# Grouped graph convolution on head nodes, then convolutional message passing with gating

A Trainium2 kernel in raw Bass, and a series of changes to it. Each change is traced through the code, then its result is given.

A first block runs a small graph layer for five node groups over the first 25 nodes of every batch element and leaves the result in `xnew`. There `second`, `to_rows` and `aggregate` on the tensor engine, `slots`, `rows` and `fuse` on the vector engine and a ReLU on the scalar engine form a pipeline over groups through the eight banks of `ps`. A second block walks the B batch elements, alternating between two halves of `xrow`: normalisation, convolutions, similarity weights, message passing and a gated update. Its results are turned into rows in banks 4 to 7, added to `xrow` in the two halves of `ot`, and stored by the sync engine. Within a block, the order between engines comes from semaphore counts; in the second block most products use high and low half-precision parts.

## The inputs

The reference program's inputs, by name, type and shape:

~~~text
x: float32 [16, 1024, 256]
adj: float32 [16, 1024, 1024]
L0_gnn_W1: float32 [5, 256, 512]
L0_gnn_b1: float32 [5, 512]
L0_gnn_W2: float32 [5, 512, 256]
L0_gnn_b2: float32 [5, 256]
L0_gnn_fusion_w: float32 [5]
L1_gnn_w_se: float32 [3, 256]
L1_gnn_b_se: float32 [3]
L1_gnn_conv1_w: float32 [256, 256, 1]
L1_gnn_bn1_g: float32 [256]
L1_gnn_bn1_b: float32 [256]
L1_gnn_bn1_m: float32 [256]
L1_gnn_bn1_v: float32 [256]
L1_gnn_conv2_w: float32 [256, 256, 17]
L1_gnn_bn2_g: float32 [256]
L1_gnn_bn2_b: float32 [256]
L1_gnn_bn2_m: float32 [256]
L1_gnn_bn2_v: float32 [256]
L1_gnn_w_msg: float32 [256, 256]
L1_gnn_b_msg: float32 [256]
L1_gnn_w_ih: float32 [768, 512]
L1_gnn_b_ih: float32 [768]
L1_gnn_w_hh: float32 [768, 256]
L1_gnn_b_hh: float32 [768]
~~~

## The kernel

This version passes the check below. Parts that the changes do not touch are left out, as marked.

~~~python
from contextlib import ExitStack
import concourse.bass as bass
from concourse import mybir
F32 = mybir.dt.float32
F16 = mybir.dt.float16
BF16 = mybir.dt.bfloat16
ALU = mybir.AluOpType
ACT = mybir.ActivationFunctionType
AX = mybir.AxisListType
P = 128
HALF = 512
WSCALE = 16.0
ASCALE = 256.0
EPS = 1e-5
NODES = 25
GROUPS = [list(range(25)), list(range(9)), [0, 9, 10, 11, 12, 13, 14],
          [6, 7, 8, 12, 13, 14], [3, 4, 5, 9, 10, 11]]
RUN = [(min(g), max(g) - min(g) + 1) for g in GROUPS]
NG = len(GROUPS)
SLOT = 32
PER = P // SLOT
PAIRS = [(0, 0), (0, 1), (1, 0), (1, 1), (0, 2), (2, 0)]
def wait(engine, sem, value):
    if isinstance(value, int) and value <= 0:
        return
    engine.wait_ge(sem, value)
def build(nc, x, adj_t, adj_head, l0_w1, l0_w2, l0_b1, l0_b2, fusion_w, masks, eye_d, weights, cols_d, row_d, out):
    B, N, D = x.shape
    HID = l0_w1.shape[-1]
    C = D // P
    HC = HID // P
    T = N // P
    H = N // HALF
    Q = B // PER
    TAPS = 17
    PAD = TAPS // 2
    MW = D + 3
    OFF_CONV1 = 0
    OFF_MSG = OFF_CONV1 + C * D
    OFF_CONV2 = OFF_MSG + C * MW
    OFF_IH = OFF_CONV2 + C * TAPS * D
    OFF_HH = OFF_IH + 2 * C * 3 * D
    NW = OFF_HH + C * 3 * D
    WCHUNK = 1024
    NCHUNK = -(-NW // WCHUNK)
    assert weights.shape[1] == NW and H == 2 and C == 2 and T == 8
    with ExitStack() as ctx:
        def sem(name):
            return ctx.enter_context(nc.semaphore(name))
        def keep(name, shape, dt):
            return ctx.enter_context(nc.sbuf_tensor(name, shape, dt))
        w_hi = keep("w_hi", [P, NW], F16)
        w_lo = keep("w_lo", [P, NW], F16)
        w_raw = keep("w_raw", [P, 2, WCHUNK], F32)
        eye = keep("eye", [P, P], F32)
        eye_b = keep("eye_b", [P, P], BF16)
        cols = keep("cols", [P, 28], F32)
# ... lines 58 to 63 left out
        ps = ctx.enter_context(nc.psum_tensor("ps", [P, 8, HALF], F32))
        xnew = nc.dram_tensor("xnew", [B, NODES, D], F32).ap()
# ... lines 66 to 86 left out
        pe_s2 = sem("pe_s2")
        s2_ready = sem("s2_ready")
        pe_agg2 = sem("pe_agg2")
        act_chain = sem("act_chain")
# ... lines 91 to 104 left out
        with ExitStack() as l0:
            def sb(name, shape, dt=F32):
                return l0.enter_context(nc.sbuf_tensor(name, shape, dt))
            x0 = sb("x0", [P, Q, D])
            h0 = sb("h0", [P, Q, D])
            A = sb("A", [P, Q, P])
            AM = sb("AM", [P, NG, Q, P])
            NT = sb("NT", [P, NG, Q, P])
# ... lines 113 to 138 left out
            with nc.Block() as block:
                @block.sync
                def _(sp):
                    sp.dma_start(mask[:], masks[:, 0:NG * P].rearrange("p (g n) -> p g n", g=NG)).then_inc(l0_small, 16)
                    sp.dma_start(rowmask[:], masks[:, NG * P:]).then_inc(l0_small, 16)
                    sp.dma_start(eye[:], eye_d).then_inc(l0_small, 16)
                    sp.dma_start(cols[:], cols_d).then_inc(l0_small, 16)
                    sp.dma_start(row_b[:], row_d.partition_broadcast(P)).then_inc(l0_small, 16)
                    sp.dma_start(fus[:], fusion_w.partition_broadcast(P)).then_inc(l0_small, 16)
                    sp.dma_start(b1[:], l0_b1.rearrange("p (g h) -> p g h", g=NG)).then_inc(l0_small, 16)
                    sp.dma_start(b2[:], l0_b2.rearrange("(a g) d -> a g d", a=1)).then_inc(l0_small, 16)
                    sp.wait_ge(zeroed, 2)
                    for j in range(PER):
                        lo = SLOT * j
                        sp.dma_start(A[lo:lo + NODES, :, lo:lo + NODES],
                                     adj_head.rearrange("(q j) n m -> j n q m", j=PER)[j]).then_inc(l0_small, 16)
                        sp.dma_start(x0[lo:lo + NODES, :, :],
                                     x[:, 0:NODES, :].rearrange("(q j) n d -> j n q d", j=PER)[j]).then_inc(l0_x, 16)
                    sp.dma_start(W1[:], l0_w1.rearrange("g (c p) h -> p g c h", p=P)).then_inc(l0_w1_in, 16)
                    sp.dma_start(W2[:], l0_w2.rearrange("g (c p) d -> p g c d", p=P)).then_inc(l0_w2_in, 16)
                    for i in range(NCHUNK):
                        n = min(WCHUNK, NW - i * WCHUNK)
                        if i >= 2:
                            sp.wait_ge(w_used, i - 1)
                        sp.dma_start(w_raw[:, i % 2, 0:n], weights[:, i * WCHUNK:i * WCHUNK + n]).then_inc(w_in[i % 2], 16)
                    sp.wait_ge(xnew_ready, 1)
                    for j in range(PER):
                        sp.dma_start(xnew.rearrange("(q j) n d -> j n q d", j=PER)[j],
                                     acc[SLOT * j:SLOT * j + NODES, :, :]).then_inc(xnew_stored, 16)
                    sp.wait_ge(xnew_stored, 16 * PER)
                @block.gpsimd
                def _(pool):
                    nc.gpsimd.memset(A[:], 0.0).then_inc(zeroed, 1)
                    nc.gpsimd.memset(x0[:], 0.0).then_inc(zeroed, 1)
                    nc.gpsimd.memset(half_neg[:], -0.5).then_inc(half_set, 1)
                    nc.gpsimd.memset(s2T[:], 0.0).then_inc(zeroed, 1)
                    nc.gpsimd.memset(ones[:], 1.0).then_inc(zeroed, 1)
                    pool.wait_ge(half_set, 1)
                    pool.wait_ge(deg_ready, 1)
                    nc.gpsimd.tensor_tensor(dinv[:].rearrange("p g q -> p (g q)"), deg[:].rearrange("p g q -> p (g q)"),
                                            half_neg[:], ALU.pow).then_inc(pool_dinv, 1)
                    pool.wait_ge(var0_ready, 1)
                    nc.gpsimd.tensor_tensor(rs0[:], rs0[:], half_neg[:, 0:Q], ALU.pow).then_inc(pool_rstd0, 1)
                    pool.wait_ge(var_bn, 1)
                    nc.gpsimd.tensor_tensor(bn_scale[:], bn_scale[:], half_neg[:, 0:4], ALU.pow).then_inc(pool_bn, 1)
                @block.vector
                def _(dve):
                    step = [0]
                    def link(ins):
                        step[0] += 1
                        ins.then_inc(chain, 1)
                        dve.wait_ge(chain, step[0])
                    dve.wait_ge(l0_small, 16 * (8 + PER))
                    link(nc.vector.tensor_tensor(A[:], A[:], eye[:].unsqueeze(1).to_broadcast([P, Q, P]), ALU.add))
                    for g in range(NG):
                        last = nc.vector.tensor_tensor(AM[:, g], A[:], mask[:, g].unsqueeze(1).to_broadcast([P, Q, P]), ALU.mult)
# ... lines 195 to 213 left out
                    link(nc.vector.tensor_tensor(AM[:].rearrange("p g q n -> p (g q) n"), AM[:].rearrange("p g q n -> p (g q) n"),
                                                 dinv[:].rearrange("p g q -> p (g q)").unsqueeze(2).to_broadcast([P, NG * Q, P]), ALU.mult))
                    nc.vector.tensor_copy(eye_b[:], eye[:]).then_inc(b_ready, 1)
                    dve.wait_ge(pool_rstd0, 1)
                    for q in range(Q):
# ... lines 219 to 243 left out
                        n = min(WCHUNK, NW - i * WCHUNK)
                        cut = slice(i * WCHUNK, i * WCHUNK + n)
                        dve.wait_ge(w_in[i % 2], 16 * (i // 2 + 1))
                        nc.vector.tensor_scalar(w_hi[:, cut], w_raw[:, i % 2, 0:n], WSCALE, None, ALU.mult).then_inc(w_split, 1)
                        dve.wait_ge(w_split, i + 1)
                        nc.vector.scalar_tensor_tensor(w_lo[:, cut], w_raw[:, i % 2, 0:n], WSCALE, w_hi[:, cut],
                                                       ALU.mult, ALU.subtract).then_inc(w_used, 1)
                    dve.wait_ge(zeroed, 4)
                    def slots(g):
                        lo, n = RUN[g]
                        for d in range(C):
                            i = g * C + d
                            dve.wait_ge(pe_w2, i + 1)
                            if g >= 2:
                                dve.wait_ge(pe_s2, 2 * (g - 1))
                            nc.vector.tensor_copy(s2T[:, g % 2, d, :, lo:lo + n],
                                                  ps[:, 5 + i % 3, 0:B * n].rearrange("p (b n) -> p b n", n=n)).then_inc(s2t_ready, 1)
                    def rows(g):
                        for k in range(2):
                            i = 2 * g + k
                            dve.wait_ge(pe_s2, i + 1)
                            if g >= 2:
                                dve.wait_ge(pe_agg2, 2 * (g - 1))
                            nc.vector.tensor_copy(S2[:, g % 2, 2 * k:2 * k + 2, :],
                                                  ps[:, i % 2, :].rearrange("p (q d) -> p q d", q=2)).then_inc(s2_ready, 1)
                    def fuse(g):
                        dve.wait_ge(relu2, 2 * g + 2)
                        if g == 0:
                            dve.wait_ge(h0_ready, 1)
                            nc.vector.tensor_tensor(acc[:], x0[:], r2[:, 0], ALU.add).then_inc(acc_done, 1)
                        else:
                            dve.wait_ge(acc_done, g)
                            ins = nc.vector.tensor_tensor(acc[:], acc[:], r2[:, g % 2], ALU.add)
                            ins.then_inc(xnew_ready if g == NG - 1 else acc_done, 1)
                    for g in range(NG + 2):
                        if g < NG:
                            slots(g)
                        if 1 <= g <= NG:
                            rows(g - 1)
                        if g >= 2:
                            fuse(g - 2)
                @block.scalar
                def _(act):
                    act.wait_ge(fus_max, 1)
                    nc.scalar.activation(fex[:], fus[:], ACT.Exp).then_inc(fus_ready, 1)
                    for i in range(NG * C):
                        g, c = divmod(i, C)
                        act.wait_ge(pe_agg1, i + 1)
                        nc.scalar.activation(gT[g][:, c, :], ps[:, 5 + i % 3, 0:B * RUN[g][1]], ACT.Copy).then_inc(g_ready, 1)
                    for i in range(NG * HC):
                        g, hc = divmod(i, HC)
                        act.wait_ge(pe_w1, i + 1)
                        nc.scalar.activation(h2[g][:, hc, :], ps[:, i % 5, 0:B * RUN[g][1]], ACT.Relu,
                                             bias=b1[:, g, hc:hc + 1]).then_inc(h2_ready, 1)
                    act.wait_ge(rw_ready, 1)
                    for i in range(NG * 2):
                        g, k = divmod(i, 2)
                        act.wait_ge(pe_agg2, i + 1)
                        if g >= 2:
                            act.wait_ge(acc_done, g - 1)
                        nc.scalar.activation(r2[:, g % 2, 2 * k:2 * k + 2, :],
                                             ps[:, 2 + i % 3, :].rearrange("p (q d) -> p q d", q=2),
                                             ACT.Relu, scale=rw[:, g:g + 1]).then_inc(relu2, 1)
                @block.tensor
                def _(pe):
                    pe.wait_ge(b_ready, 1)
                    pe.wait_ge(chain, 9)
                    for g in range(NG):
                        for q in range(Q):
                            last = nc.tensor.transpose(ps[:, g, q * P:(q + 1) * P], AM[:, g, q], eye[:])
                        last.then_inc(pe_nt, 1)
                    pe.wait_ge(h0_ready, 1)
                    for i in range(NG * C):
                        g, c = divmod(i, C)
                        lo, n = RUN[g]
                        pe.wait_ge(nt_ready, g + 1)
                        wait(pe, g_ready, i - 2)
                        for q in range(Q):
                            last = nc.tensor.matmul(ps[:, 5 + i % 3, q * PER * n:(q + 1) * PER * n].rearrange("p (j n) -> p j n", n=n),
                                                    h0[:, q, c * P:(c + 1) * P],
                                                    NT[:, g, q].rearrange("p (j n) -> p j n", n=SLOT)[:, :, lo:lo + n],
                                                    start=True, stop=True)
                        last.then_inc(pe_agg1, 1)
                    pe.wait_ge(l0_w1_in, 16)
                    for i in range(NG * HC):
                        g, hc = divmod(i, HC)
                        n = B * RUN[g][1]
                        pe.wait_ge(g_ready, C * (g + 1))
                        pe.wait_ge(nt_ready, NG)
                        wait(pe, h2_ready, i - 4)
                        for c in range(C):
                            last = nc.tensor.matmul(ps[:, i % 5, 0:n], W1[:, g, c, hc * P:(hc + 1) * P], gT[g][:, c, :],
                                                    start=(c == 0), stop=(c == C - 1))
                        last.then_inc(pe_w1, 1)
                    def second(g):
                        n = B * RUN[g][1]
                        for d in range(C):
                            i = g * C + d
                            wait(pe, s2t_ready, i - 2)
                            for hc in range(HC):
                                last = nc.tensor.matmul(ps[:, 5 + i % 3, 0:n], W2[:, g, hc, d * P:(d + 1) * P], h2[g][:, hc, :],
                                                        start=(hc == 0), stop=(hc == HC - 1))
                            last.then_inc(pe_w2, 1)
                    def to_rows(g):
                        pe.wait_ge(s2t_ready, C * (g + 1))
                        for k in range(2):
                            i = 2 * g + k
                            wait(pe, s2_ready, i - 1)
                            for q in range(2):
                                for d in range(C):
                                    src = s2T[:, g % 2, d, (2 * k + q) * PER:(2 * k + q + 1) * PER, :].rearrange("p b n -> p (b n)")
                                    last = nc.tensor.transpose(ps[:, i % 2, q * D + d * P:q * D + (d + 1) * P], src, eye[:])
                            last.then_inc(pe_s2, 1)
                    def aggregate(g):
                        for k in range(2):
                            i = 2 * g + k
                            pe.wait_ge(s2_ready, i + 1)
                            wait(pe, relu2, i - 2)
                            for q in range(2):
                                dst = ps[:, 2 + i % 3, q * D:(q + 1) * D]
                                nc.tensor.matmul(dst, NT[:, g, 2 * k + q], S2[:, g % 2, 2 * k + q], start=True, stop=False)
                                last = nc.tensor.matmul(dst, ones[0:1, :], b2[0:1, g, :], start=False, stop=True)
                            last.then_inc(pe_agg2, 1)
                    pe.wait_ge(l0_w2_in, 16)
                    pe.wait_ge(g_ready, NG * C)
                    pe.wait_ge(h2_ready, NG * HC)
                    pe.wait_ge(zeroed, 4)
                    for g in range(NG + 2):
                        if g < NG:
                            second(g)
                        if 1 <= g <= NG:
                            to_rows(g - 1)
                        if g >= 2:
                            aggregate(g - 2)
        def sb(name, shape, dt=F32):
            return ctx.enter_context(nc.sbuf_tensor(name, shape, dt))
        xrow = sb("xrow", [P, 2, T, D])
        xn = sb("xn", [P, T, D])
        res = xn[:].rearrange("p t d -> p (t d)").rearrange("p (c n) -> p c n", c=C)
        hf = sb("hf", [P, 2, HALF])
        h_hi = sb("h_hi", [P, 2, C, N], F16)
        h_lo = sb("h_lo", [P, 2, C, N], F16)
        h1f = sb("h1f", [P, 2, HALF])
        h1_hi = sb("h1_hi", [P, C, N + 2 * PAD], F16)
        h1_lo = sb("h1_lo", [P, C, N + 2 * PAD], F16)
        mf = sb("mf", [P, 2, D])
# ... lines 390 to 398 left out
        RS = sb("RS", [P, T, P], BF16)
        LS = sb("LS", [P, T, P], BF16)
        RT = sb("RT", [P, N], BF16)
        LT = sb("LT", [P, N], BF16)
        E = sb("E", [P, 2, N])
# ... lines 404 to 412 left out
        tz = sb("tz", [P, 2, HALF])
        ot = sb("ot", [P, 2, 2, D])
        stats = sb("stats", [P, T, 6])
        mv = sb("mv", [P, T, 3])
# ... lines 417 to 472 left out
        pool_d = sem("pool_d")
        stored = [sem(f"out_stored{i}") for i in range(2)]
        block = ctx.enter_context(nc.Block())
        def batches(engine, body):
            body(0, 0, 0, False)
            with engine.Fori(0, B // 2 - 1) as j:
                body(2 * j + 1, 1, j, False)
                body(2 * j + 2, 0, j + 1, False)
            body(B - 1, 1, B // 2 - 1, True)
        def first(b):
            return isinstance(b, int) and b == 0
        @block.sync
        def _(sp):
            def load_x(b, p):
                sp.dma_start(xrow[NODES:P, p, 0, :], x[b, NODES:P, :]).then_inc(x_in[p], 16)
                sp.dma_start(xrow[:, p, 1:T, :], x[b, P:N, :].rearrange("(t p) d -> p t d", p=P)).then_inc(x_in[p], 16)
                sp.dma_start(xrow[0:NODES, p, 0, :], xnew[b]).then_inc(x_in[p], 16)
            def load_adj(b, t):
                wait(sp, a_done, T * b + t - 1)
                sp.dma_start(adj[:, t % 2, :], adj_t[b, t * P:(t + 1) * P, :]).then_inc(adj_in[t % 2], 16)
            def body(b, p, q, last):
                if not first(b):
                    for k in range(4):
                        sp.wait_ge(out_done, 4 * (b - 1) + k + 1)
                        sp.dma_start(out[b - 1, 2 * k * P:2 * (k + 1) * P, :].rearrange("(t p) d -> p t d", p=P),
                                     ot[:, k % 2]).then_inc(stored[k % 2], 16)
                if not last:
                    load_x(b + 1, 1 - p)
                for t in range(2, T):
                    load_adj(b, t)
                if not last:
                    load_adj(b + 1, 0)
                    load_adj(b + 1, 1)
            load_x(0, 0)
            load_adj(0, 0)
            load_adj(0, 1)
            batches(sp, body)
            for k in range(4):
                sp.wait_ge(out_done, 4 * (B - 1) + k + 1)
                sp.dma_start(out[B - 1, 2 * k * P:2 * (k + 1) * P, :].rearrange("(t p) d -> p t d", p=P),
                             ot[:, k % 2]).then_inc(stored[k % 2], 16)
            for i in range(2):
                sp.wait_ge(stored[i], 16 * (2 * B + 1))
        @block.gpsimd
        def _(pool):
            for buf in (h1_hi, h1_lo):
                nc.gpsimd.memset(buf[:, :, 0:PAD], 0.0).then_inc(pads, 1)
                nc.gpsimd.memset(buf[:, :, PAD + N:], 0.0).then_inc(pads, 1)
            for i in range(2):
                nc.gpsimd.memset(ot[:, i], 0.0).then_inc(stored[i], 16)
            nc.gpsimd.memset(RS[:], 0.0).then_inc(pads, 1)
            nc.gpsimd.memset(LS[:], 0.0).then_inc(pads, 1)
            def norm(b):
                pool.wait_ge(ln_var, b + 1)
                nc.gpsimd.tensor_tensor(rstd[:], rstd[:], half_neg[:, 0:T], ALU.pow).then_inc(pool_rstd, 1)
            def body(b, p, q, last):
                for t in range(T):
                    pool.wait_ge(act_ahi, T * b + t + 1)
                    nc.gpsimd.tensor_tensor(a_lo[:, t % 4], E[:, t % 2], a_hi[:, t % 4], ALU.subtract).then_inc(pool_alo, 1)
                    if t == 1 and not last:
                        norm(b + 1)
                for i in range(4):
                    m, h = divmod(i, 2)
                    pool.wait_ge(act_cand, 4 * b + i + 1)
                    nc.gpsimd.tensor_tensor(res[:, m, h * HALF:(h + 1) * HALF], h_hi[:, p, m, h * HALF:(h + 1) * HALF],
                                            cand[:, h], ALU.subtract).then_inc(pool_d, 1)
            norm(0)
            batches(pool, body)
        @block.scalar
        def _(act):
            def hidden(b, p):
                for i in range(4):
                    act.wait_ge(pe_h, 4 * b + i + 1)
                    wait(act, h_done, 4 * b + i - 1)
                    nc.scalar.activation(hf[:, i % 2], ps[:, i, :], ACT.Relu).then_inc(act_h, 1)
            def body(b, p, q, last):
                for i in range(4):
                    m = i // 2
                    act.wait_ge(pe_conv1, 4 * b + i + 1)
                    wait(act, h1_done, 4 * b + i - 1)
                    nc.scalar.activation(h1f[:, i % 2], ps[:, 4 + i, :], ACT.Relu, bias=bn_shift[:, m:m + 1],
                                         scale=bn_psum[:, m:m + 1]).then_inc(act_h1, 1)
                wait(act, pe_in, 4 * b)
                for t in range(T):
                    act.wait_ge(msg_f, T * b + t + 1)
                    nc.scalar.activation(m_hi[:, t], mf[:, t % 2], ACT.Relu).then_inc(act_msg, 1)
                wait(act, pe_dist, T * b)
                for i, dst in enumerate((RT, LT)):
                    act.wait_ge(pe_stack, 2 * b + i + 1)
                    nc.scalar.activation(dst[:], ps[:, 4 + i, :].bitcast(BF16), ACT.Copy).then_inc(act_stack, 1)
                def weigh(t):
                    bank = 0 if t >= 4 else (4 if t % 2 else 6)
                    act.wait_ge(pe_dist, T * b + t + 1)
                    wait(act, pool_alo, T * b + t - 1)
                    nc.scalar.activation(E[:, t % 2], ps[:, bank:bank + 2, :].rearrange("p a n -> p (a n)"), ACT.Exp,
                                         bias=nsq[:, t:t + 1]).then_inc(act_exp, 1)
                    act.wait_ge(a_done, T * b + t + 1)
                    wait(act, pe_chunk, T * b + t - 3)
                    nc.scalar.activation(a_hi[:, t % 4], E[:, t % 2], ACT.Copy).then_inc(act_ahi, 1)
                def conv2_relu(m):
                    for h in range(H):
                        act.wait_ge(c2_done, 4 * b + 2 * m + h + 1)
                        nc.scalar.activation(c2f[:, h], c2f[:, h], ACT.Relu, bias=bn_shift[:, 2 + m:3 + m]).then_inc(act_xc, 1)
# ... lines 576 to 581 left out
                for i in range(4):
                    act.wait_ge(pe_chunk, T * (b + 1))
                    wait(act, n_done, 4 * b + i - 1)
                    nc.scalar.activation(nf[:, i % 2], ps[:, 4 + i, :], ACT.Copy, scale=1.0 / ASCALE).then_inc(act_nmp, 1)
                if not last:
                    hidden(b + 1, 1 - p)
                for m in range(C):
                    for h in range(H):
                        i = 4 * b + 2 * m + h
                        act.wait_ge(pe_hn, i + 1)
                        wait(act, g_res, i - 1)
                        nc.scalar.activation(cand[:, h], ps[:, h, :], ACT.Identity, bias=gate_b[:, 4 + m:5 + m],
                                             scale=0.5 / WSCALE).then_inc(act_hn, 1)
# ... lines 595 to 608 left out
        def _(dve):
            def norm_stats(b, p, q):
                dve.wait_ge(x_in[p], 48 * (q + 1))
                for t in range(T):
                    last = nc.vector.bn_stats(stats[:, t], xrow[:, p, t])
                last.then_inc(ln_stats, 1)
                dve.wait_ge(ln_stats, b + 1)
                nc.vector.tensor_tensor(mv[:, :, 0], stats[:, :, 1], stats[:, :, 4], ALU.add)
                nc.vector.tensor_tensor(mv[:, :, 1], stats[:, :, 1], stats[:, :, 4], ALU.subtract)
                nc.vector.tensor_tensor(mv[:, :, 2], stats[:, :, 2], stats[:, :, 5], ALU.add).then_inc(ln_sums, 1)
                dve.wait_ge(ln_sums, b + 1)
                nc.vector.tensor_scalar(mv[:, :, 0], mv[:, :, 0], 0.5, None, ALU.mult)
                nc.vector.tensor_tensor(mv[:, :, 1], mv[:, :, 1], mv[:, :, 1], ALU.mult)
                nc.vector.tensor_scalar(mv[:, :, 2], mv[:, :, 2], 1.0 / D, EPS, ALU.mult, ALU.add).then_inc(ln_terms, 1)
                dve.wait_ge(ln_terms, b + 1)
                nc.vector.scalar_tensor_tensor(rstd[:], mv[:, :, 1], 0.25, mv[:, :, 2], ALU.mult, ALU.add).then_inc(ln_var, 1)
            def norm_apply(b, p):
                dve.wait_ge(pool_rstd, b + 1)
                wait(dve, pe_out, 4 * b - 4)
                for t in range(T):
                    nc.vector.tensor_scalar(xn[:, t], xrow[:, p, t], mv[:, t, 0:1], rstd[:, t:t + 1],
                                            ALU.subtract, ALU.mult).then_inc(ln_xn, 1)
            def hidden(b, p):
                for i in range(4):
                    c, h = divmod(i, 2)
                    cut = slice(h * HALF, (h + 1) * HALF)
                    dve.wait_ge(act_h, 4 * b + i + 1)
                    nc.vector.tensor_copy(h_hi[:, p, c, cut], hf[:, i % 2]).then_inc(h_hi_done, 1)
                    dve.wait_ge(h_hi_done, 4 * b + i + 1)
                    nc.vector.tensor_tensor(h_lo[:, p, c, cut], hf[:, i % 2], h_hi[:, p, c, cut], ALU.subtract).then_inc(h_done, 1)
            def body(b, p, q, last):
                wait(dve, pe_conv2, 4 * b)
                if first(b):
                    dve.wait_ge(pads, 6)
# ... lines 643 to 649 left out
                def low_message(t):
                    dve.wait_ge(act_msg, T * b + t + 1)
                    nc.vector.scalar_tensor_tensor(m_lo[:, t], mf[:, t % 2], 0.0, m_hi[:, t],
                                                   ALU.max, ALU.subtract).then_inc(m_done, 1)
                for t in range(T):
                    dve.wait_ge(pe_msg, T * b + t + 1)
                    wait(dve, m_done, T * b + t - 1)
                    nc.vector.scalar_tensor_tensor(emb[:, t, 0:3], ps[:, t % 4, D:MW], 1.0 / WSCALE, row_b[:, D:MW],
                                                   ALU.mult, ALU.add)
# ... lines 659 to 665 left out
                CH = 7
                n = 0
                def link(ins):
                    nonlocal n
                    n += 1
                    ins.then_inc(emb_chain, 1)
                    dve.wait_ge(emb_chain, CH * b + n)
                wait(dve, act_exp, T * b)
                dve.wait_ge(msg_f, T * (b + 1))
                link(nc.vector.tensor_tensor(ssq[:], emb[:, :, 0:3], emb[:, :, 0:3], ALU.mult))
# ... lines 676 to 681 left out
                link(nc.vector.tensor_copy(parts[2][:], emb_r[:]))
                wait(dve, pe_stack, 2 * b)
                for k, (left, right) in enumerate(PAIRS):
                    if first(b) and left == 0:
# ... lines 686 to 689 left out
                def weigh(t):
                    dve.wait_ge(adj_in[t % 2], 16 * (4 * b + t // 2 + 1))
                    dve.wait_ge(act_exp, T * b + t + 1)
                    nc.vector.scalar_tensor_tensor(E[:, t % 2], E[:, t % 2], ASCALE, adj[:, t % 2],
                                                   ALU.mult, ALU.mult).then_inc(a_done, 1)
                def conv2_out(m):
                    for h in range(H):
                        i = 4 * b + 2 * m + h
                        cut = slice(h * HALF, (h + 1) * HALF)
                        dve.wait_ge(pe_conv2, i + 1)
                        wait(dve, xc_done, i - 1)
                        nc.vector.scalar_tensor_tensor(c2f[:, h], ps[:, 2 * m + h, :], bn_psum[:, 2 + m:3 + m],
                                                       h_hi[:, p, m, cut], ALU.mult, ALU.add).then_inc(c2_hi, 1)
                        dve.wait_ge(c2_hi, i + 1)
                        nc.vector.tensor_tensor(c2f[:, h], c2f[:, h], h_lo[:, p, m, cut], ALU.add).then_inc(c2_done, 1)
                    if m == 0:
                        wait(dve, pe_in, 4 * b)
                    for h in range(H):
                        i = 4 * b + 2 * m + h
# ... lines 709 to 723 left out
                    weigh(t)
                conv2_out(1)
                for i in range(4):
                    c, h = divmod(i, 2)
                    cut = slice(h * HALF, (h + 1) * HALF)
                    dve.wait_ge(act_nmp, 4 * b + i + 1)
                    nc.vector.tensor_copy(n_hi[:, c, cut], nf[:, i % 2]).then_inc(n_hi_done, 1)
                    dve.wait_ge(n_hi_done, 4 * b + i + 1)
                    nc.vector.tensor_tensor(n_lo[:, c, cut], nf[:, i % 2], n_hi[:, c, cut], ALU.subtract).then_inc(n_done, 1)
                if not last:
                    hidden(b + 1, 1 - p)
                for m in range(C):
                    for h in range(H):
                        i = 4 * b + 2 * m + h
                        dve.wait_ge(act_r, i + 1)
                        nc.vector.scalar_tensor_tensor(cand[:, h], tr[:, h], 1.0, cand[:, h], ALU.add, ALU.mult).then_inc(g_rh, 1)
                        dve.wait_ge(pe_in, i + 1)
                        dve.wait_ge(g_rh, i + 1)
                        nc.vector.scalar_tensor_tensor(cand[:, h], ps[:, 6 + h, :], 1.0 / WSCALE, cand[:, h],
                                                       ALU.mult, ALU.add).then_inc(g_cand, 1)
                    for h in range(H):
                        i = 4 * b + 2 * m + h
                        cut = slice(h * HALF, (h + 1) * HALF)
                        dve.wait_ge(pool_d, i + 1)
                        nc.vector.tensor_tensor(res[:, m, cut], res[:, m, cut], h_lo[:, p, m, cut], ALU.add).then_inc(g_dlo, 1)
                        dve.wait_ge(g_dlo, i + 1)
                        dve.wait_ge(act_z, i + 1)
                        nc.vector.scalar_tensor_tensor(res[:, m, cut], tz[:, h], 1.0, res[:, m, cut], ALU.add, ALU.mult).then_inc(g_mix, 1)
                        dve.wait_ge(g_mix, i + 1)
                        nc.vector.scalar_tensor_tensor(res[:, m, cut], res[:, m, cut], 0.5, cand[:, h],
                                                       ALU.mult, ALU.add).then_inc(g_res, 1)
            def add_rows(b, p):
                for k in range(4):
                    dve.wait_ge(pe_out, 4 * b + k + 1)
                    dve.wait_ge(stored[k % 2], 16 * (2 * b + k // 2 + 1))
                    nc.vector.tensor_tensor(ot[:, k % 2], ps[:, 4 + k, :].rearrange("p (t d) -> p t d", t=2),
                                            xrow[:, p, 2 * k:2 * k + 2], ALU.add).then_inc(out_done, 1)
            norm_stats(0, 0, 0)
            norm_apply(0, 0)
            hidden(0, 0)
            batches(dve, body)
            add_rows(B - 1, 1)
        @block.tensor
        def _(pe):
            def weight(off, k, width, lo, n):
                at = off + k * width + lo
                return w_hi[:, at:at + n], w_lo[:, at:at + n]
            def three(banks, w, v_hi, v_lo, start, stop):
                for n, (wt, v) in enumerate(((w[0], v_hi), (w[0], v_lo), (w[1], v_hi))):
                    for h, bank in enumerate(banks):
                        out_ins[h] = nc.tensor.matmul(ps[:, bank, :], wt, v(h), start=(start and n == 0), stop=(stop and n == 2))
            out_ins = [None, None]
            def transposed(b):
                for i in range(4):
                    c, h = divmod(i, 2)
                    pe.wait_ge(ln_xn, T * b + 4 * h + 4)
                    if not first(b):
                        if i == 0:
                            pe.wait_ge(act_exp, T * b)
                        if i == 2:
                            pe.wait_ge(c2_hi, 4 * b)
                    for t in range(4):
                        last = nc.tensor.transpose(ps[:, i, t * P:(t + 1) * P], xn[:, 4 * h + t, c * P:(c + 1) * P], eye[:])
                    last.then_inc(pe_h, 1)
            def to_rows(b):
                pe.wait_ge(g_res, 4 * (b + 1))
                for k in range(4):
                    for t in range(2):
                        for c in range(C):
                            last = nc.tensor.transpose(ps[:, 4 + k, t * D + c * P:t * D + (c + 1) * P],
                                                       res[:, c, (2 * k + t) * P:(2 * k + t + 1) * P], eye[:])
                    last.then_inc(pe_out, 1)
            def body(b, p, q, last):
                pe.wait_ge(h_done, 4 * (b + 1))
                wait(pe, act_z, 4 * b)
                wait(pe, g_cand, 4 * b)
                for m in range(C):
                    for k in range(C):
# ... lines 802 to 805 left out
                    out_ins[1].then_inc(pe_conv1, 1)
                wait(pe, act_hn, 4 * b)
                wait(pe, act_r, 4 * b)
                if first(b):
                    pe.wait_ge(act_h, 4)
                for t in range(T):
                    if t >= 4:
                        pe.wait_ge(msg_f, T * b + t - 3)
                    for k in range(C):
                        wh, wl = weight(OFF_MSG, k, MW, 0, MW)
                        cut = slice(t * P, (t + 1) * P)
                        for n, (v, w) in enumerate(((h_hi, wh), (h_hi, wl), (h_lo, wh))):
                            ins = nc.tensor.matmul(ps[:, t % 4, 0:MW], v[:, p, k, cut], w,
                                                   start=(k == 0 and n == 0), stop=(k == C - 1 and n == 2))
                    ins.then_inc(pe_msg, 1)
# ... lines 821 to 824 left out
                def stacks():
                    pe.wait_ge(stack_done, b + 1)
                    if first(b):
                        pe.wait_ge(act_h1, 4)
                    wait(pe, out_done, 4 * b)
                    for i, src in enumerate((RS, LS)):
                        for t in range(T):
                            ins = nc.tensor.transpose(ps[:, 4 + i, :].bitcast(BF16)[:, t * P:(t + 1) * P], src[:, t], eye_b[:])
                        ins.then_inc(pe_stack, 1)
                def distances(t):
# ... lines 835 to 845 left out
                    for h in range(H):
                        ins = nc.tensor.matmul(ps[:, bank + h, :], LT[:, t * P:(t + 1) * P], RT[:, h * HALF:(h + 1) * HALF],
                                               start=True, stop=True)
                    ins.then_inc(pe_dist, 1)
                def passing(t):
                    if t == 0:
                        pe.wait_ge(act_exp, T * b + 4)
                    pe.wait_ge(pool_alo, T * b + t + 1)
                    if t == 0:
                        pe.wait_ge(m_done, T * (b + 1))
                    for d in range(C):
                        cut = slice(d * P, (d + 1) * P)
                        three((4 + 2 * d, 5 + 2 * d), (m_hi[:, t, cut], m_lo[:, t, cut]),
                              lambda h: a_hi[:, t % 4, h * HALF:(h + 1) * HALF],
                              lambda h: a_lo[:, t % 4, h * HALF:(h + 1) * HALF], t == 0, t == T - 1)
                    out_ins[1].then_inc(pe_chunk, 1)
                between = {(0, 4): [stacks]}
                for t in range(4):
# ... lines 864 to 866 left out
                    between[1, 24 + 3 * t] = [lambda t=t: passing(4 + t)]
                wait(pe, msg_f, T * (b + 1))
                for m in range(C):
                    for s in range(C * TAPS):
# ... lines 871 to 882 left out
                def gate(banks, col, srcs, done):
                    for n, (off, k, hi, lo) in enumerate(srcs):
                        three(banks, weight(off, k, 3 * D, col, P), hi, lo, n == 0, n == len(srcs) - 1)
                    out_ins[0].then_inc(done, 1)
                    out_ins[1].then_inc(done, 1)
                def operand(off, k, hi, lo):
                    return (off, k, lambda h: hi[:, h * HALF:(h + 1) * HALF], lambda h: lo[:, h * HALF:(h + 1) * HALF])
# ... lines 890 to 920 left out
def kernel(x, adj, L0_gnn_W1, L0_gnn_b1, L0_gnn_W2, L0_gnn_b2, L0_gnn_fusion_w,
# ... lines 922 to 927 left out
    def chunks(w):
        w = np.asarray(w)
        return np.moveaxis(w.reshape(w.shape[0] // P, P, -1), 0, 1).reshape(P, -1)
    def columns(v):
        return np.asarray(v).reshape(-1, P).T
# ... lines 933 to 938 left out
    arrays = {
# ... lines 940 to 947 left out
        "masks": masks,
        "eye": np.eye(P, dtype=np.float32),
        "weights": np.concatenate([
            chunks(t(L1_gnn_conv1_w[:, :, 0])),
# ... lines 952 to 962 left out
    args = [nc.dram_tensor(name, a.shape, mybir.dt.from_np(a.dtype), kind="ExternalInput").ap()
            for name, a in arrays.items()]
    out = nc.dram_tensor("out_0", x.shape, F32, kind="ExternalOutput").ap()
# ... lines 966 to 969 left out
~~~

## The check

Each version is built for the chip and then run in the instruction-level simulator with its race detector on. The run must end, and the outputs must be finite and agree with the reference within bounds. A version can fail by a data race (a PSUM bank conflict among them), a semaphore race, a deadlock, NaN or inf, wrong values, a read of memory that it has not written, or a refusal by the build. The simulator fills memory that was never written with NaN and refuses most reads of bytes that still belong to an earlier tile.

## Change 1, to the kernel above

~~~diff
--- before.py
+++ after.py
@@ -348,11 +348,11 @@
                         pe.wait_ge(s2t_ready, C * (g + 1))
                         for k in range(2):
                             i = 2 * g + k
-                            wait(pe, s2_ready, i - 1)
+                            wait(pe, s2_ready, i - 3)
                             for q in range(2):
                                 for d in range(C):
                                     src = s2T[:, g % 2, d, (2 * k + q) * PER:(2 * k + q + 1) * PER, :].rearrange("p b n -> p (b n)")
-                                    last = nc.tensor.transpose(ps[:, i % 2, q * D + d * P:q * D + (d + 1) * P], src, eye[:])
+                                    last = nc.tensor.transpose(ps[:, i % 4, q * D + d * P:q * D + (d + 1) * P], src, eye[:])
                             last.then_inc(pe_s2, 1)
                     def aggregate(g):
                         for k in range(2):
~~~

In `to_rows` the transposes now go to bank `i % 4` of `ps` instead of `i % 2`, and the wait on `s2_ready` asks for `i - 3` instead of `i - 1`. Two things are to be checked: whether `rows` reads each result from the bank that `to_rows` wrote, and whether every bank `to_rows` writes holds no `aggregate` result that the scalar engine has yet to read.

`to_rows` numbers its results i = 2 * g + k. For i = 0 and 1, `i % 4` and `i % 2` name the same bank. At i = 2 the transposes go to bank 2, while `rows(1)` reads `ps[:, i % 2, :]`, bank 0, which still holds group 0. That copy waits for `pe_s2` at 3 and raises `s2_ready` to 3.

The tensor engine returns to bank 0 at i = 4, in `to_rows(2)`. There `wait(pe, s2_ready, i - 3)` asks for 1, and `aggregate(0)` before it asked for 2 at most. The wait for `s2t_ready` at 6 is met by `slots(2)`, which precedes `rows(1)` on the vector engine. Nothing orders this write after the i = 2 read of bank 0, so two engines can be in one bank together.

The second place fails too: `aggregate(1)` leaves i = 3 in bank 2, and `to_rows(3)` overwrites it at i = 6 without waiting for its `relu2`. That comes one tensor pass later, and wrong rows are compared only after the run.

Verdict: it fails with a data race.

Result: the version failed with a data race.

~~~text
PsumBankConflict: PSUM bank conflict (core 0): PE WRITE(ps) and the earlier DVE READ(ps) both use PSUM bank 0, partitions 0-31, and nothing orders them: the earlier instruction is DVE instruction #89 and engine PE is only synchronized with DVE instructions through #88. Two engines may not access one 2048-byte PSUM bank within the same 32-partition quadrant at the same time, reads included and whether or not their bytes overlap (here partitions 0-127 on DVE and 0-127 on PE): the bank is one single-ported RAM per partition and the hardware does not arbitrate. On trn2 the NEFF runs to completion and NRT reports TRAINIUM_NC_ERROR_TYPE_PSUM_COLLISION (NRT_EXEC_COMPLETED_WITH_ERR, code 1004), a colliding read can return corrupted data and a colliding Activation or DVE write is mostly dropped; measured for every pairing of a PE write, an Activation read or write and a DVE read or write in one block, clean across quadrants and across banks. Order the two with a semaphore wait, or put them on different banks. (neuron-cc's scheduler fences such pairs, in a pass concourse does not run; Tile serializes the accesses to each PSUM bank.)
[cut]
~~~

## Change 2, to the kernel above

~~~diff
--- before.py
+++ after.py
@@ -512,14 +512,12 @@
                 sp.dma_start(out[B - 1, 2 * k * P:2 * (k + 1) * P, :].rearrange("(t p) d -> p t d", p=P),
                              ot[:, k % 2]).then_inc(stored[k % 2], 16)
             for i in range(2):
-                sp.wait_ge(stored[i], 16 * (2 * B + 1))
+                sp.wait_ge(stored[i], 16 * 2 * B)
         @block.gpsimd
         def _(pool):
             for buf in (h1_hi, h1_lo):
                 nc.gpsimd.memset(buf[:, :, 0:PAD], 0.0).then_inc(pads, 1)
                 nc.gpsimd.memset(buf[:, :, PAD + N:], 0.0).then_inc(pads, 1)
-            for i in range(2):
-                nc.gpsimd.memset(ot[:, i], 0.0).then_inc(stored[i], 16)
             nc.gpsimd.memset(RS[:], 0.0).then_inc(pads, 1)
             nc.gpsimd.memset(LS[:], 0.0).then_inc(pads, 1)
             def norm(b):
@@ -755,7 +753,7 @@
             def add_rows(b, p):
                 for k in range(4):
                     dve.wait_ge(pe_out, 4 * b + k + 1)
-                    dve.wait_ge(stored[k % 2], 16 * (2 * b + k // 2 + 1))
+                    wait(dve, stored[k % 2], 16 * (2 * b + k // 2))
                     nc.vector.tensor_tensor(ot[:, k % 2], ps[:, 4 + k, :].rearrange("p (t d) -> p t d", t=2),
                                             xrow[:, p, 2 * k:2 * k + 2], ALU.add).then_inc(out_done, 1)
             norm_stats(0, 0, 0)
~~~

The memsets of `ot`, with their increments of `stored`, are removed, and the waits on `stored` in `add_rows` and at the sync engine's end each ask for 16 less. Two things are to be checked: whether `add_rows` overwrites a half of `ot` only after the store that last read it has landed, and whether the final wait on `stored[i]` covers every store to `out`.

Each half of `ot` is written by `add_rows` and read by the store of the same k, which waits for `out_done` at that write's count. Before step k of batch b, its half has had 2 * b + k // 2 stores of 16 each, and `wait(dve, stored[k % 2], 16 * (2 * b + k // 2))` asks for exactly that sum. The next store of the half needs the `out_done` of the write behind this wait, so at most one store per half is in flight and two cannot mix their increments. For b = 0 and k below 2 the value is 0: no store has read the half, and the write fills all of its two D-wide rows.

The sync engine stores batches 0 to B - 2 in `body` and batch B - 1 after `batches`, two stores per half each. `stored[i]` ends at 16 * 2B, the value of the final wait, so that wait covers every store.

The removed memsets never fed `pads`: four pad memsets plus `RS` and `LS` still make the 6 that the vector engine awaits.

Verdict: it passes the check.

Result: the version passed the check.

## Change 3, to the kernel above

~~~diff
--- before.py
+++ after.py
@@ -275,13 +275,15 @@
                             dve.wait_ge(acc_done, g)
                             ins = nc.vector.tensor_tensor(acc[:], acc[:], r2[:, g % 2], ALU.add)
                             ins.then_inc(xnew_ready if g == NG - 1 else acc_done, 1)
-                    for g in range(NG + 2):
-                        if g < NG:
-                            slots(g)
-                        if 1 <= g <= NG:
-                            rows(g - 1)
-                        if g >= 2:
-                            fuse(g - 2)
+                    slots(0)
+                    slots(1)
+                    rows(0)
+                    for g in range(1, NG):
+                        if g + 1 < NG:
+                            slots(g + 1)
+                        rows(g)
+                        fuse(g - 1)
+                    fuse(NG - 1)
                 @block.scalar
                 def _(act):
                     act.wait_ge(fus_max, 1)
@@ -302,7 +304,7 @@
                         if g >= 2:
                             act.wait_ge(acc_done, g - 1)
                         nc.scalar.activation(r2[:, g % 2, 2 * k:2 * k + 2, :],
-                                             ps[:, 2 + i % 3, :].rearrange("p (q d) -> p q d", q=2),
+                                             ps[:, 4 + i % 4, :].rearrange("p (q d) -> p q d", q=2),
                                              ACT.Relu, scale=rw[:, g:g + 1]).then_inc(relu2, 1)
                 @block.tensor
                 def _(pe):
~~~

The vector engine's loop over `slots`, `rows` and `fuse` is written out with separate first and last calls, and the scalar engine's read into `r2` moves from bank `2 + i % 3` to `4 + i % 4`. Two things are to be checked: whether the new call order lets every wait between vector and tensor engines be met, and whether the bank read into `r2` holds that `aggregate` result.

The removed loop called `slots(g)`, `rows(g - 1)` and `fuse(g - 2)` in pass g. Written out, that is `slots(0)`; `slots(1)`, `rows(0)`; `slots(2)`, `rows(1)`, `fuse(0)`; and on to `rows(4)`, `fuse(3)`; `fuse(4)`. The new lines make the same calls in the same order, so the waits stand as they did.

`aggregate` writes bank `2 + i % 3`, so i = 0 lies in bank 2 and i = 1 in bank 3. The scalar engine now reads banks 4 and 5. Bank 4 was filled whole by the group 4 transposes, so i = 0 takes wrong but written data, which is compared only after the run.

At i = 1 it reads all 512 columns of bank 5. The tensor engine fills that bank in the `pe_agg1` phase and in `second`, at most B * RUN[g][1] columns wide. With four values of q, B is 16, and the widest run is 25: 400 columns. Columns 400 to 511 are unwritten. Later tensor writes to banks 4 and 5 are unordered with these reads too, but however they fall those columns stay unwritten.

Verdict: it reads memory that it has not written, or goes out of bounds.

Result: the version read memory that it had not written, or went out of bounds.

~~~text
RuntimeError: Attempt to read data for psum tensor ps (id: 1) accessed memory that's partially uninitialized
~~~
